# Layer 1 gather staging: buffer count, its semaphores and the scratch placement around it

A Trainium2 kernel in raw Bass, reviewed for correctness before it was run.

## The reference

~~~python
import numpy as np
import jax
import jax.numpy as jnp
def _softmax(x, axis=-1):
    return jax.nn.softmax(x, axis=axis)
def _gelu(x):
    return jax.nn.gelu(x, approximate=True)
def _silu(x):
    return jax.nn.silu(x)
def _sigmoid(x):
    return jax.nn.sigmoid(x)
def _layernorm(x, axis=-1, eps=1e-05):
    m = jnp.mean(x, axis=axis, keepdims=True)
    v = jnp.var(x, axis=axis, keepdims=True)
    return (x - m) / jnp.sqrt(v + eps)
def _scatter_add(tgt, idx, src, axis=0):
    return tgt.at[idx].add(src)
def _segment_sum(src, seg, n):
    return jax.ops.segment_sum(src, seg, n)
kernel_name = 'mk_cond_resid_d4_seqx_r8_10d49c'
def setup_inputs(seed: int=0):
    np.random.seed(seed)
    _w = jnp.asarray
    def _rec_inputs():
        import jax
        import jax.numpy as jnp
        _rk = jax.random.key(seed)
        x = 7.22e-05 + 1 * jax.random.normal(jax.random.fold_in(_rk, 1), (128, 32, 128), jnp.float32)
        _lenS = 32 - jax.random.randint(jax.random.fold_in(_rk, 7), (128,), 0, max(1, 32 // 4) + 1, jnp.int32)
        _lenS2 = 32 - jax.random.randint(jax.random.fold_in(_rk, 8), (128,), 0, max(1, 32 // 4) + 1, jnp.int32)
        cond_8 = -0.104238 + 1.01173 * jax.random.normal(jax.random.fold_in(_rk, 11), (128, 8), jnp.float32)
        return (x, cond_8)
    x, cond_8 = _rec_inputs()
    def _L0_cond_setup():
        import jax, jax.numpy as jnp
        import numpy as np
        TOP_K = 2
        NUM_MOE_LAYERS = 12
        def _gemma_mlp(x, gate_w, up_w, down_w):
            g = jnp.einsum('bsh,hi->bsi', x, gate_w)
            u = jnp.einsum('bsh,hi->bsi', x, up_w)
            return jnp.einsum('bsi,ih->bsh', jax.nn.gelu(g, approximate=True) * u, down_w)
        key = jax.random.key(seed)
        ks = jax.random.split(key, 8)
        B, S, H, I, E = (32, 32, 128, 512, 8)
        std = 0.02
        return {'x': jax.random.normal(ks[0], (B, S, H), jnp.float32), 'router_logits': jax.random.normal(ks[1], (B, E), jnp.float32), 'skill_gate': jax.random.normal(ks[2], (E, H, I), jnp.float32) * std, 'skill_up': jax.random.normal(ks[3], (E, H, I), jnp.float32) * std, 'skill_down': jax.random.normal(ks[4], (E, I, H), jnp.float32) * std, 'shared_gate': jax.random.normal(ks[5], (H, I), jnp.float32) * std, 'shared_up': jax.random.normal(ks[6], (H, I), jnp.float32) * std, 'shared_down': jax.random.normal(ks[7], (I, H), jnp.float32) * std}
    _L0_cond_all = _L0_cond_setup()
    _L0_cond_in = {k: v for k, v in _L0_cond_all.items() if k in ('skill_gate', 'skill_up', 'skill_down', 'shared_gate', 'shared_up', 'shared_down')}
    del _L0_cond_all
    def _L1_cond_setup():
        import jax, jax.numpy as jnp
        import numpy as np
        R = 16
        ALPHA = 32.0
        SCALING = ALPHA / R
        key = jax.random.key(seed)
        ks = jax.random.split(key, 6)
        B, T, C, O, E = (16, 1500, 128, 128, 8)
        x = jax.random.normal(ks[0], (B, T, C), dtype=jnp.float32)
        w = jax.random.uniform(ks[1], (B, E), dtype=jnp.float32)
        W_base = jax.random.normal(ks[2], (O, C), dtype=jnp.float32) * 0.02
        b_base = jax.random.normal(ks[3], (O,), dtype=jnp.float32) * 0.02
        As = jax.random.normal(ks[4], (E, R, C), dtype=jnp.float32) * 0.02
        Bs = jax.random.normal(ks[5], (E, O, R), dtype=jnp.float32) * 0.02
        return {'x': x, 'w': w, 'W_base': W_base, 'b_base': b_base, 'As': As, 'Bs': Bs}
    _L1_cond_all = _L1_cond_setup()
    _L1_cond_in = {k: v for k, v in _L1_cond_all.items() if k in ('W_base', 'b_base', 'As', 'Bs')}
    del _L1_cond_all
    def _L2_cond_setup():
        import jax, jax.numpy as jnp
        import numpy as np
        key = jax.random.key(seed)
        k1, k2, k3, k4, k5 = jax.random.split(key, 5)
        B, N, T, O, G = (32, 32, 128, 128, 8)
        x = jax.random.normal(k1, (B, N, T), dtype=jnp.float32)
        y = jax.random.uniform(k2, (B, G), dtype=jnp.float32)
        weight = jax.random.normal(k3, (G, O, T), dtype=jnp.float32) * (1.0 / np.sqrt(T))
        mask = jax.random.uniform(k4, (O, T), dtype=jnp.float32)
        bias = jax.random.normal(k5, (O,), dtype=jnp.float32)
        return {'x': x, 'y': y, 'weight': weight, 'mask': mask, 'bias': bias}
    _L2_cond_all = _L2_cond_setup()
    _L2_cond_in = {k: v for k, v in _L2_cond_all.items() if k in ('weight', 'mask', 'bias')}
    del _L2_cond_all
    def _L3_cond_setup():
        import jax, jax.numpy as jnp
        import numpy as np
        B, S, D = (16, 256, 128)
        E, H = (8, 256)
        key = jax.random.key(seed)
        ks = jax.random.split(key, 8)
        scale = 0.02
        x = jax.random.normal(ks[0], (B, S, D), dtype=jnp.float32)
        opcode_onehot = jax.random.uniform(ks[1], (B, E), dtype=jnp.float32)
        W_up = jax.random.normal(ks[2], (E, H, D), dtype=jnp.float32) * scale
        b_up = jnp.zeros((E, H), dtype=jnp.float32)
        W_gate = jax.random.normal(ks[3], (E, H, D), dtype=jnp.float32) * scale
        b_gate = jnp.zeros((E, H), dtype=jnp.float32)
        W_down = jax.random.normal(ks[4], (E, D, H), dtype=jnp.float32) * scale
        b_down = jnp.zeros((E, D), dtype=jnp.float32)
        return {'x': x, 'opcode_onehot': opcode_onehot, 'W_up': W_up, 'b_up': b_up, 'W_gate': W_gate, 'b_gate': b_gate, 'W_down': W_down, 'b_down': b_down}
    _L3_cond_all = _L3_cond_setup()
    _L3_cond_in = {k: v for k, v in _L3_cond_all.items() if k in ('W_up', 'b_up', 'W_gate', 'b_gate', 'W_down', 'b_down')}
    del _L3_cond_all
    return {'x': x, 'cond_8': cond_8, 'L0_cond_skill_gate': _L0_cond_in['skill_gate'], 'L0_cond_skill_up': _L0_cond_in['skill_up'], 'L0_cond_skill_down': _L0_cond_in['skill_down'], 'L0_cond_shared_gate': _L0_cond_in['shared_gate'], 'L0_cond_shared_up': _L0_cond_in['shared_up'], 'L0_cond_shared_down': _L0_cond_in['shared_down'], 'L1_cond_W_base': _L1_cond_in['W_base'], 'L1_cond_b_base': _L1_cond_in['b_base'], 'L1_cond_As': _L1_cond_in['As'], 'L1_cond_Bs': _L1_cond_in['Bs'], 'L2_cond_weight': _L2_cond_in['weight'], 'L2_cond_mask': _L2_cond_in['mask'], 'L2_cond_bias': _L2_cond_in['bias'], 'L3_cond_W_up': _L3_cond_in['W_up'], 'L3_cond_b_up': _L3_cond_in['b_up'], 'L3_cond_W_gate': _L3_cond_in['W_gate'], 'L3_cond_b_gate': _L3_cond_in['b_gate'], 'L3_cond_W_down': _L3_cond_in['W_down'], 'L3_cond_b_down': _L3_cond_in['b_down']}
def reference(x, cond_8, L0_cond_skill_gate, L0_cond_skill_up, L0_cond_skill_down, L0_cond_shared_gate, L0_cond_shared_up, L0_cond_shared_down, L1_cond_W_base, L1_cond_b_base, L1_cond_As, L1_cond_Bs, L2_cond_weight, L2_cond_mask, L2_cond_bias, L3_cond_W_up, L3_cond_b_up, L3_cond_W_gate, L3_cond_b_gate, L3_cond_W_down, L3_cond_b_down):
    import jax
    import jax.numpy as jnp
    def _L0_cond_ref(x, router_logits, skill_gate, skill_up, skill_down, shared_gate, shared_up, shared_down):
        import jax, jax.numpy as jnp
        import numpy as np
        TOP_K = 2
        NUM_MOE_LAYERS = 12
        def _gemma_mlp(x, gate_w, up_w, down_w):
            g = jnp.einsum('bsh,hi->bsi', x, gate_w)
            u = jnp.einsum('bsh,hi->bsi', x, up_w)
            return jnp.einsum('bsi,ih->bsh', jax.nn.gelu(g, approximate=True) * u, down_w)
        B = x.shape[0]
        E = skill_gate.shape[0]
        rw = jax.nn.softmax(router_logits.astype(jnp.float32), axis=-1)
        w, sel = jax.lax.top_k(rw, TOP_K)
        w = w / w.sum(axis=-1, keepdims=True)
        w = w.astype(x.dtype)
        scale = 1.0 / NUM_MOE_LAYERS
        w = scale * w + (1.0 - scale) * jax.lax.stop_gradient(w)
        dense_w = jnp.zeros((B, E), x.dtype).at[jnp.arange(B)[:, None], sel].add(w)
        def step(acc, params):
            g, u, d, we = params
            return (acc + we[:, None, None] * _gemma_mlp(x, g, u, d), None)
        out, _ = jax.lax.scan(step, jnp.zeros_like(x), (skill_gate, skill_up, skill_down, dense_w.T))
        out = out + _gemma_mlp(x, shared_gate, shared_up, shared_down)
        return out
    def _L1_cond_ref(x, w, W_base, b_base, As, Bs):
        import jax, jax.numpy as jnp
        import numpy as np
        R = 16
        ALPHA = 32.0
        SCALING = ALPHA / R
        out = jnp.einsum('btc,oc->bto', x, W_base) + b_base
        h = jnp.einsum('btc,erc->bter', x, As)
        lora = jnp.einsum('bter,eor,be->bto', h, Bs, w)
        return out + lora * SCALING
    def _L2_cond_ref(x, y, weight, mask, bias):
        import jax, jax.numpy as jnp
        import numpy as np
        masked_w = weight * mask[None, :, :]
        w_bot = jnp.einsum('bg,got->bot', y, masked_w)
        return jnp.einsum('bnt,bot->bno', x, w_bot) + bias
    def _L3_cond_ref(x, opcode_onehot, W_up, b_up, W_gate, b_gate, W_down, b_down):
        import jax, jax.numpy as jnp
        import numpy as np
        B, S, D = (16, 256, 128)
        E, H = (8, 256)
        expert = jnp.argmax(opcode_onehot, axis=-1)
        wu, bu = (W_up[expert], b_up[expert])
        wg, bg = (W_gate[expert], b_gate[expert])
        wd, bd = (W_down[expert], b_down[expert])
        up = jnp.einsum('bsd,bhd->bsh', x, wu) + bu[:, None, :]
        gate = jnp.einsum('bsd,bhd->bsh', x, wg) + bg[:, None, :]
        hidden = jax.nn.silu(up) * gate
        out = jnp.einsum('bsh,bdh->bsd', hidden, wd) + bd[:, None, :]
        return out
    x = x + _L0_cond_ref(x, cond_8, L0_cond_skill_gate, L0_cond_skill_up, L0_cond_skill_down, L0_cond_shared_gate, L0_cond_shared_up, L0_cond_shared_down)
    x = x + _L1_cond_ref(x, cond_8, L1_cond_W_base, L1_cond_b_base, L1_cond_As, L1_cond_Bs)
    x = x + _L2_cond_ref(x, cond_8, L2_cond_weight, L2_cond_mask, L2_cond_bias)
    x = x + _L3_cond_ref(x, cond_8, L3_cond_W_up, L3_cond_b_up, L3_cond_W_gate, L3_cond_b_gate, L3_cond_W_down, L3_cond_b_down)
    return x
_drawn_inputs = setup_inputs
def setup_inputs(seed=0):
    import zlib
    import numpy as np
    out = dict(_drawn_inputs(seed))
    spreads = {'L3_cond_b_up': (0.0, 0.8), 'L3_cond_b_gate': (0.0, 0.8), 'L3_cond_b_down': (0.0, 2.0)}
    factors = {'L0_cond_skill_gate': 7.062,
     'L0_cond_skill_up': 7.011,
     'L0_cond_skill_down': 6.989,
     'L0_cond_shared_gate': 5.311,
     'L0_cond_shared_up': 5.221,
     'L0_cond_shared_down': 5.211,
     'L1_cond_b_base': 10.36,
     'L3_cond_W_up': 2.813,
     'L3_cond_W_gate': 2.747,
     'L3_cond_W_down': 2.717}
    for name, (base, spread) in spreads.items():
        noise = np.random.default_rng([zlib.crc32(name.encode()), seed]).standard_normal(out[name].shape)
        drawn = base * np.exp(spread * noise) if base else spread * noise
        out[name] = jnp.asarray(drawn.astype(out[name].dtype))
    for name, factor in factors.items():
        out[name] = (out[name] * factor).astype(out[name].dtype)
    return out
~~~

## The kernel before

This version deadlocked:

~~~text
DeadlockException: Deadlock detected!
simulate(): machine quiescent with 17 timeline(s) still parked — deadlock:
  core 0 I-1057: parked on SemWait { wait: SyncWait { sync_type: semaphore, id: 168, ant_name: Some("l1_hs"), wait_mode: sem_ge_imm, wait_value: Some(1), wait_reg: None }, receive_overhead_ns: 8 }
  core 0 I-1059: parked on DeviceAcquire { device: Engine { engine: Activation, component: WAIT_STAGE }, role: OTHER, parts: DeviceParts { mask: 65535, mode: 0 } }
  core 0 I-1061: parked on DeviceAcquire { device: Engine { engine: Activation, component: WAIT_STAGE }, role: OTHER, parts: DeviceParts { mask: 65535, mode: 0 } }
  core 0 I-1063: parked on DeviceAcquire { device: Engine { engine: Activation, component: WAIT_STAGE }, role: OTHER, parts: DeviceParts { mask: 65535, mode: 0 } }
  core 0 I-1065: parked on DeviceAcquire { device: Engine { engine: Activation, component: WAIT_STAGE }, role: OTHER, parts: DeviceParts { mask: 65535, mode: 0 } }
  core 0 I-1698: parked on SemWait { wait: SyncWait { sync_type: semaphore, id: 167, ant_name: Some("l1_a"), wait_mode: sem_ge_imm, wait_value: Some(1), wait_reg: None }, receive_overhead_ns: 7 }
  core 0 I-1700: parked on DeviceAcquire { device: Engine { engine: DVE, component: WAIT_STAGE }, role: OTHER, parts: DeviceParts { mask: 65535, mode: 0 } }
  core 0 I-1702: parked on DeviceAcquire { device: Engine { engine: DVE, component: WAIT_STAGE }, role: OTHER, parts: DeviceParts { mask: 65535, mode: 0 } }
[cut]
~~~

Parts that the change does not touch are left out, as marked.

~~~python
from contextlib import ExitStack
import numpy as np
import concourse.bass as bass
from concourse import mybir
ALU = mybir.AluOpType
ACT = mybir.ActivationFunctionType
AX_X = mybir.AxisListType.X
F32 = mybir.dt.float32
F32R = mybir.dt.float32r
BF16 = mybir.dt.bfloat16
I32 = mybir.dt.int32
POOL = (mybir.EngineType.Pool,)
PE = (mybir.EngineType.PE,)
SP = (mybir.EngineType.SP,)
P = 128
B, S, F = 128, 32, 128
E, I0, I3, R = 8, 512, 256, 16
TOPK, LAYERS = 2, 12
TB = P // S
TB_SHIFT = TB.bit_length() - 1
T0 = (B * TOPK + E * (TB - 1)) // TB
T3 = (B + E * (TB - 1)) // TB
N0, N3 = T0 * TB, T3 * TB
G = 16
NG = B // G
# ... lines 26 to 28 left out
ZC = 4
SC = S // ZC
LOADC = 4
CREDIT = 2
C_ID, C_U, C_ONE, C_B = 0, 128, 256, 384
C_DESC = 385
C_IOTA = C_DESC + E
C_T4 = C_IOTA + N0
C_ZC = C_T4 + 72
C_Y = C_ZC + ZC
C_END = C_Y + 3
W_PART = (0, 0, 1, 1, 0, 2)
Y_PART = (0, 1, 0, 1, 2, 0)
KY = E * len(W_PART)
# ... lines 43 to 46 left out
def constants():
    c = np.zeros((P, C_END), np.float32)
    p = np.arange(P)
    c[:, C_ID:C_ID + P] = np.eye(P)
    c[:, C_U:C_U + P] = p[:, None] < p[None, :]
    c[:, C_ONE:C_ONE + P] = 1
    c[:, C_B] = p
    c[:, C_DESC:C_DESC + E] = E - np.arange(E)
    c[:, C_IOTA:C_IOTA + N0] = np.arange(N0)
    c[:, C_T4:C_T4 + 72] = TB * np.arange(72)
    c[:, C_ZC:C_ZC + ZC] = np.arange(ZC)
    for row in range(KY):
        for half in (0, 64):
            c[half + row, C_Y + Y_PART[row // E]] = 1
    return c
def build(nc, consts_d, cond_d, xt_d, w0_d, w1_d, cond_er_d, b1_d, w2_d, mask_d, condt_d, b2_d, w3_d, b3_d, out_d):
    z_d = nc.dram_tensor("layer0_slots", (N0 * S, F), F32, kind="Internal").ap()
    w2_split = nc.dram_tensor("layer2_weight_parts", (3, E, P, F), BF16, kind="Internal").ap()
    b3_split = nc.dram_tensor("layer3_bias_split", (2, P, E * B3 // P), F32, kind="Internal").ap()
    with ExitStack() as ctx:
        def sb(name, shape, dt=F32):
            return ctx.enter_context(nc.sbuf_tensor(name, shape, dt))
        def sem(name):
            return ctx.enter_context(nc.semaphore(name))
        SIZE_A, SIZE_B, SIZE_C, SIZE_D, SIZE_W = 98304, 32768, 16384, 24576, 24576
        SIZE_ALL = SIZE_A + SIZE_B + SIZE_C + SIZE_D + SIZE_W
        sb("arena", [P, SIZE_ALL // 4])
        A = nc.sbuf_base - SIZE_ALL
        RB = A + SIZE_A
        RC = RB + SIZE_B
        RD = RC + SIZE_C
        RW = RD + SIZE_D
        def at(name, offset, shape, dt=F32):
            return nc.alloc_sbuf_tensor_at(name, shape, dt, offset=offset)
        wx = at("expert_weights", A, [P, E, 2, W0], F32R)
        xt = at("x_hi_lo", RB, [P, B, 2, S], F32R)
        xraw = at("x_raw", RC, [P, B, S])
        res = at("residual", RC, [P, B, S])
        ws = at("shared_weights", RD, [P, 2, W0], F32R)
        stage = at("weight_stage", RD + 12288, [P, 2, W0])
        gt = at("gelu_out", RW, [P, 2, 512])
        h = at("hidden", RW + 4096, [P, 2, 512])
        hh = at("hidden_hi", RW + 8192, [P, 2, 512], F32R)
        hl = at("hidden_lo", RW + 12288, [P, 2, 512], F32R)
        xs = at("tile_x", RW + 16384, [P, 2, 2, TB, S], F32R)
        ysb = at("tile_out", RW + 18432, [P, 2, 2, F])
        cmp_t = at("tile_compare", RW + 20480, [P, E, 72])
        sel0 = at("slot_onehot0", RW + 22784, [P, N0], BF16)
        sel3 = at("slot_onehot3", RW + 23360, [P, N3], BF16)
        before3 = at("slot_before3", RW + 23680, [P, N3], BF16)
        wstk = at("w2_stack", A + 49152, [64 + KY, F // 2, F], BF16)
        wbot = at("w_bot", A + 65536, [P, B, F])
        gath = at("gathered", RB, [P, 2, 2, SC * F])
        w2raw = at("w2_raw", RD, [P, E, F])
        w2p = at("w2_parts", RD + 4096, [P, 3, E, F], BF16)
        mask = at("mask", RD + 12288, [P, F])
        w1raw = at("w1_raw", RD + 12800, [P, 3 * F])
        er_raw = at("cond_er_raw", RD + 14336, [P, B])
        yraw = at("cond_t_raw", RD + 14848, [P, B])
        yp = at("cond_t_parts", RD + 15360, [P, 3, B], BF16)
        ysum = at("cond_t_sum", RD + 16128, [P, B])
        b3raw = at("b3_raw", RD + 16896, [P, E * B3 // P])
        b3h = at("b3_hi", RD + 17408, [P, E * B3 // P], F32R)
        b3l = at("b3_lo", RD + 17920, [P, E * B3 // P], F32R)
        x1 = at("x1", RW, [P, 3, 512])
        x1h = at("x1_hi", RW + 6144, [P, 3, 512], F32R)
        x1l = at("x1_lo", RW + 12288, [P, 3, 512], F32R)
        hsh = at("adapter_hi", RW + 18432, [P, 2, 512], F32R)
        hsl = at("adapter_lo", RD + 18432, [P, 2, 512], F32R)
        w3raw = at("w3_raw", RW + 18432, [P, 2, W3])
        hs = at("adapter_h", RB + 30720, [P, 512])
        w3 = at("w3_hi_lo", A, [P, E, 2, W3], F32R)
        x3t = at("x3_hi_lo", A + 49152, [P, B, 2, S], F32R)
        b3 = at("b3_rows", RD, [2, E, B3], F32R)
        st = at("silu_out", RW, [P, 2, I3])
        h3 = at("hidden3", RW + 2048, [P, 2, I3])
        h3h = at("hidden3_hi", RW + 4096, [P, 2, I3], F32R)
        h3l = at("hidden3_lo", RW + 6144, [P, 2, I3], F32R)
        xs3 = at("tile_x3", RW + 8192, [P, 2, 2, TB, S], F32R)
        osb = at("tile_out3", RW + 10240, [P, 2, 2, F])
        yres3 = at("tile_rest3", RW + 12288, [P, 2, F])
        kc = sb("constants", [P, C_END])
        kb = sb("constants_bf16", [P, 257], BF16)
        ident = kc[:, C_ID:C_ID + P]
        before = kb[:, 0:P]
        ones = kb[:, P:2 * P]
        batch = kb[:, 2 * P:2 * P + 1]
        ident_r = sb("identity_zero_identity", [P, 3 * P], F32R)
        ones_r = sb("ones_r", [2, P], F32R)
        cond = sb("cond", [P, E])
        rt = sb("route_scratch", [P, 24, E])
        oh = sb("onehots", [P, 2, E])
# ... lines 139 to 144 left out
        pos = sb("pos", [P, 3])
        idx = sb("gather_rows", [P, ZC, 2], I32)
        rw = sb("rw", [P, 2])
        wt = sb("top_weights", [P, 2])
        sc = sb("scalars", [P, 8])
        batch0 = sb("slot_batch0", [1, N0], I32)
        batch3 = sb("slot_batch3", [1, N3], I32)
        expert0 = sb("tile_expert0", [1, 72], I32)
        expert3 = sb("tile_expert3", [1, 40], I32)
        row3 = sb("slot_row3", [1, N3], I32)
        tmp3 = sb("slot_tmp3", [1, 2, N3])
        w1 = sb("w1_hi_lo", [P, 2, 3 * F], F32R)
        er = sb("cond_er", [P, B])
        ystk = sb("cond_stack", [P, B], BF16)
        yres = sb("tile_rest", [P, 2, F])
        b1 = sb("b1", [P, 1])
        b2 = sb("b2", [P, 1])
        ps = ctx.enter_context(nc.psum_tensor("ps", [P, 8, 512], F32))
        def bank(n, width=512):
            return ps[:, n, 0:width]
        def dbank(n, start=0, end=F):
            return ps[:, bass.ds(n, 1), start:end].rearrange("p a n -> p (a n)")
        def gen_out(n):
            return F // 2 * (n % 2) + 4 * (n // 2)
        ld_c = sem("ld_constants")
        ld_x = [sem(f"ld_x{i}") for i in range(LOADC)]
        ld_w = [sem(f"ld_stage{i}") for i in range(2)]
        stage_free = sem("stage_free")
        ld_late = sem("ld_late")
        ld_g = [sem(f"ld_gather{i}") for i in range(2)]
        ld_w3 = [sem(f"ld_w3{i}") for i in range(2)]
        route = sem("route_step")
        late = sem("late_step")
        exp_done = sem("exp_done")
        max_done = sem("max_done")
        pair_done = sem("pair_done")
        rank_done = sem("rank_done")
        sel_done = sem("sel_done")
        slots_done = sem("slots_done")
        tables = sem("tables_done")
        consts_done = sem("consts_done")
        x_hi = sem("x_hi")
        x_lo = sem("x_lo")
        ws_hi = sem("ws_hi")
        ws_lo = sem("ws_lo")
        wx_hi = sem("wx_hi")
        wx_lo = sem("wx_lo")
        sh_gate, sh_up, sh_gelu, sh_mul, sh_hi, sh_lo, sh_down, sh_out = (
            sem("sh_" + n) for n in ("gate", "up", "gelu", "mul", "hi", "lo", "down", "out"))
        (m_xs, m_gate, m_up, m_gelu, m_mul, m_turn, m_hi, m_lo, m_down, m_rest, m_out) = (
            sem("moe_" + n) for n in ("xs", "gate", "up", "gelu", "mul", "turn", "hi", "lo", "down", "rest", "out"))
# ... lines 196 to 200 left out
        gen_mm, gen_act, gen_dve = sem("gen_mm"), sem("gen_act"), sem("gen_dve")
        mix1, mix2, wt_done = sem("mix1"), sem("mix2"), sem("wt_done")
        (l_turn, l_x1, l_x1h, l_x1l, l_a, l_hs, l_hsh, l_hsl, l_o, l_x2) = (
            sem("l1_" + n) for n in ("turn", "x1", "x1h", "x1l", "a", "hs", "hsh", "hsl", "o", "x2"))
        b3_hi, b3_lo, b3_rows = sem("b3_hi"), sem("b3_lo"), sem("b3_rows")
        w3_hi, w3_lo = sem("w3_hi"), sem("w3_lo")
# ... lines 207 to 213 left out
        def _(sp):
# ... lines 215 to 225 left out
            with sp.Fori(0, E // 2) as i:
                for half in range(2):
                    e = 2 * i + half
                    sp.wait_ge(stage_free, e + 1)
                    if half == 1:
                        sp.wait_ge(ws_lo, 1)
                    sp.dma_start(stage[:, 1 - half, :], w0_d[bass.ds(e, 1)].rearrange("a p n -> p (a n)")).then_inc(
                        ld_w[1 - half], 16)
            sp.wait_ge(wx_lo, E)
# ... lines 235 to 238 left out
            with sp.Fori(0, T0 // 2) as i:
                sp.wait_ge(m_out, finished(2 * i + 1))
                for half in range(2):
                    sp.dma_start(z_d[bass.ds(2 * P * i + P * half, P), :],
                                 ysb[:, bass.ds(i % 2, 1), half, :].rearrange("p a n -> p (a n)")).then_inc(z_done, 16)
                sp.wait_ge(z_done, 16 * 2 * (i + 1))
                sp.sem_inc(z_free, 1)
# ... lines 246 to 269 left out
            def store(i, parity, count):
                sp.wait_ge(e_out, finished(2 * i + 1))
                _, rows = nc.values_load_multi_w_load_instructions(
                    row3[0:1, bass.ds(2 * TB * i, 2 * TB)], engines=SP, min_val=0, max_val=N3 - 1,
                    skip_runtime_bounds_check_because="the table holds a permutation of the rows")
                for half in range(2):
                    for q in range(TB):
                        sp.dma_start(out_d[bass.ds(rows[TB * half + q], 1)].rearrange("a s f -> (a s) f"),
                                     osb[q * S:(q + 1) * S, parity, half, :]).then_inc(out_pair[parity], 16)
            per = 16 * 2 * TB
# ... lines 280 to 288 left out
        def _(pool):
            pool.sem_inc(m_up, CREDIT)
            pool.sem_inc(stage_free, 1)
            for g in range(2, NG):
                pool.wait_ge(x_hi, g + 1)
                pool.wait_ge(x_lo, g)
                pool.tensor_tensor(xt[:, g * G:(g + 1) * G, 1, :], xraw[:, g * G:(g + 1) * G, :],
                                   xt[:, g * G:(g + 1) * G, 0, :].bitcast(F32), ALU.subtract).then_inc(x_lo, 1)
            with pool.Fori(0, E // 2) as i:
                for half in range(2):
                    e = 2 * i + half
                    pool.wait_ge(wx_hi, e + 1)
                    pool.tensor_tensor(wx[:, bass.ds(e, 1), 1, :].rearrange("p a n -> p (a n)"), stage[:, 1 - half, :],
                                       wx[:, bass.ds(e, 1), 0, :].rearrange("p a n -> p (a n)").bitcast(F32),
                                       ALU.subtract).then_inc(wx_lo, 1)
                    pool.wait_ge(wx_lo, e + 1)
                    pool.sem_inc(stage_free, 1)
            pool.wait_ge(tables, 2)
            pool.wait_ge(x_lo, NG)
            def bring(dst, src, table, i, used, ready):
                _, rows = nc.values_load_multi_w_load_instructions(
                    table[0:1, bass.ds(2 * TB * i, 2 * TB)], engines=POOL, min_val=0, max_val=B - 1,
                    skip_runtime_bounds_check_because="the table holds batches")
                for half in range(2):
                    pool.wait_ge(used, reusable(2 * i + half))
                    for q in range(TB):
                        last = pool.tensor_copy(dst[:, half, :, q, :],
                                                src[:, bass.ds(rows[TB * half + q], 1), :, :].rearrange("p a k s -> p (a k) s"))
                    last.then_inc(ready, 1)
            with pool.Fori(0, T0 // 2) as i:
                bring(xs, xt, batch0, i, m_up, m_xs)
            pool.wait_ge(z_done, 16 * T0)
            z_rows = z_d.rearrange("(n s) f -> n (s f)", s=SC)
            for c in range(ZC):
                if c >= 2:
                    pool.wait_ge(l_turn, 2 * (c - 1))
                for k in range(TOPK):
                    pool.indirect_dma_start(gath[:, c % 2, k, :], None, z_rows,
                                            bass.IndirectOffsetOnAxis(ap=idx[:, c, k:k + 1], axis=0)).then_inc(ld_g[c % 2], 16)
            for g in range(-2, NG):
                if g + 2 < NG:
                    n = g + 2
                    pool.wait_ge(l_x1h, n + 1)
                    pool.tensor_tensor(x1l[:, n % 3, :], x1[:, n % 3, :], x1h[:, n % 3, :].bitcast(F32), ALU.subtract).then_inc(l_x1l, 1)
                if 0 <= g + 1 < NG:
                    n = g + 1
                    pool.wait_ge(l_hsh, n + 1)
                    pool.tensor_tensor(hsl[:, n % 2, :], hs[:, :], hsh[:, n % 2, :].bitcast(F32), ALU.subtract).then_inc(l_hsl, 1)
            for n in range(NG):
                pool.wait_ge(q_hi, n + 1)
                pool.tensor_tensor(x3t[:, n * G:(n + 1) * G, 1, :], x1[:, n % 2, :].rearrange("p (b s) -> p b s", s=S),
                                   x3t[:, n * G:(n + 1) * G, 0, :].bitcast(F32), ALU.subtract).then_inc(q_lo, 1)
                pool.wait_ge(w3_hi, n + 1)
                pool.tensor_tensor(w3[:, n, 1, :], w3raw[:, n % 2, :], w3[:, n, 0, :].bitcast(F32), ALU.subtract).then_inc(w3_lo, 1)
            pool.sem_inc(e_in, CREDIT)
            pool.wait_ge(q_lo, NG)
            with pool.Fori(0, T3 // 2) as i:
                bring(xs3, x3t, batch3, i, e_in, e_xs)
        @block.scalar
        def _(act):
# ... lines 349 to 367 left out
            def expert_hi(e, buf, count):
                act.wait_ge(ld_w[buf], 16 * count)
                act.copy(wx[:, bass.ds(e, 1), 0, :].rearrange("p a n -> p (a n)"), stage[:, buf, :]).then_inc(wx_hi, 1)
            def sh_act(g, last, e, buf, count):
                for c in range(4):
                    if not (last and c == 3):
                        sh_gelu_chunk(4 * g + c + 1, (c + 1) % 4)
                    sh_hi_chunk(4 * g + c, c)
                    if c == 1 and e is not None:
                        expert_hi(e, buf, count)
            sh_gelu_chunk(0, 0)
            sh_act(0, False, 0, 1, 1)
            expert_hi(1, 0, 2)
            with act.Fori(0, (NG - 2) // 2) as i:
                sh_act(2 * i + 1, False, 2 * i + 2, 1, i + 2)
                sh_act(2 * i + 2, False, 2 * i + 3, 0, i + 3)
            sh_act(NG - 1, True, None, 0, 0)
            def gelu(t, par):
                act.wait_ge(m_gate, t + 1)
# ... lines 387 to 390 left out
                act.wait_ge(m_down, reusable(t))
                act.copy(hh[:, par, :], bank(4 + par)).then_inc(m_hi, 1)
            def rest(t, par):
                act.wait_ge(m_down, finished(t))
                act.wait_ge(m_out, reusable(t))
                act.copy(yres[:, par, :], ps[:, 6 + par, F:2 * F]).then_inc(m_rest, 1)
            gelu(0, 0)
            gelu(1, 1)
            hi(0, 0)
            with act.Fori(0, T0 // 2 - 1) as i:
                for par in range(2):
                    gelu(2 * i + 2 + par, par)
                    hi(2 * i + 1 + par, 1 - par)
                    rest(2 * i + par, par)
            hi(T0 - 1, 1)
            rest(T0 - 2, 0)
            rest(T0 - 1, 1)
            act.wait_ge(ld_late, 16 * 6)
            act.copy(w1[:, 0, :], w1raw[:, :]).then_inc(w1_hi, 1)
            act.copy(b3h[:, :], b3raw[:, :]).then_inc(b3_hi, 1)
            def mix_first(c):
                act.wait_ge(ld_g[c % 2], 32 * (c // 2 + 1))
                act.activation(gath[:, c % 2, 0, :], gath[:, c % 2, 0, :], ACT.Copy, scale=wt[:, 0:1]).then_inc(mix1, 1)
            act.wait_ge(wt_done, 1)
            for g in range(-3, NG - 1):
                if g + 3 < NG and (g + 3) % 2 == 0:
                    mix_first((g + 3) // 2)
                if 0 <= g + 2 < NG:
                    n = g + 2
                    act.wait_ge(l_x1, n + 1)
                    if n >= 3:
                        act.wait_ge(l_o, n - 2)
                    act.copy(x1h[:, n % 3, :], x1[:, n % 3, :]).then_inc(l_x1h, 1)
                if 0 <= g + 1 < NG:
                    n = g + 1
                    act.wait_ge(l_hs, n + 1)
                    if n >= 2:
                        act.wait_ge(l_o, n - 1)
                    act.copy(hsh[:, n % 2, :], hs[:, :]).then_inc(l_hsh, 1)
            act.activation(sc[:, 7:8], kc[:, 0:1], ACT.Silu)
            act.wait_ge(l_hsl, NG)
            for n in range(0, F // 4, 2):
                act.wait_ge(gen_mm, n + 1)
                act.copy(wbot[:, :, gen_out(n):gen_out(n) + 4].rearrange("p b o -> p o b"),
# ... lines 435 to 465 left out
        def _(dve):
# ... lines 467 to 476 left out
            step(dve.tensor_reduce(sc[:, 0:1], cond[:, :], AX_X, ALU.max))
            dve.tensor_scalar(sc[:, 1:2], sc[:, 0:1], -1.0, None, ALU.mult).then_inc(max_done, 1)
            dve.tensor_copy(ident_r[:, 0:P], ident).then_inc(consts_done, 1)
            dve.tensor_scalar(ident_r[:, P:2 * P], ident, 0.0, None, ALU.mult).then_inc(consts_done, 1)
            dve.tensor_copy(ident_r[:, 2 * P:3 * P], ident).then_inc(consts_done, 1)
            dve.tensor_copy(ones_r[:, :], kc[0:2, C_ONE:C_ONE + P]).then_inc(consts_done, 1)
            step(dve.tensor_copy(kb[:, :], kc[:, C_U:C_U + 257]))
# ... lines 484 to 493 left out
            step(dve.tensor_scalar(oh[:, 1, :], desc, sc[:, 4:5], None, ALU.is_equal))
            dve.tensor_tensor(pair[:, 0:E], oh[:, 0, :], oh[:, 1, :], ALU.add).then_inc(pair_done, 1)
            dve.tensor_copy(pair[:, E:2 * E], oh[:, 0, :]).then_inc(pair_done, 1)
            dve.memset(scan[:, :, :, 0:E], 0.0).then_inc(pair_done, 1)
# ... lines 498 to 522 left out
            def route_slots():
# ... lines 524 to 528 left out
                dve.scalar_tensor_tensor(out=sel0[:, :], in0=iota, scalar=pos[:, 1:2], in1=sel0[:, :],
                                         op0=ALU.is_equal, op1=ALU.add).then_inc(sel_done, 1)
                dve.tensor_scalar(sel3[:, :], iota[:, 0:N3], pos[:, 2:3], None, ALU.is_equal).then_inc(sel_done, 1)
                dve.tensor_scalar(before3[:, :], iota[:, 0:N3], pos[:, 2:3], None, ALU.is_gt).then_inc(sel_done, 1)
            def route_experts():
                t4 = kc[0:1, C_T4:C_T4 + 72]
# ... lines 535 to 539 left out
            def route_tables():
# ... lines 541 to 548 left out
                for k in range(TOPK):
                    dve.scalar_tensor_tensor(out=idx[:, :, k], in0=pos[:, k:k + 1].to_broadcast([P, ZC]), scalar=float(ZC),
                                             in1=kc[:, C_ZC:C_ZC + ZC], op0=ALU.mult, op1=ALU.add).then_inc(tables, 1)
            def sh_mul_chunk(n, c):
                dve.wait_ge(sh_up, n + 1)
                dve.wait_ge(sh_gelu, finished(n))
                dve.wait_ge(sh_lo, reusable(n))
                dve.tensor_tensor(h[:, c % 2, :], gt[:, c % 2, :], bank(2 * (c % 2) + 1), ALU.mult).then_inc(sh_mul, 1)
            def sh_lo_chunk(n, c):
                dve.wait_ge(sh_hi, n + 1)
                dve.tensor_tensor(hl[:, c % 2, :], h[:, c % 2, :], hh[:, c % 2, :].bitcast(F32), ALU.subtract).then_inc(sh_lo, 1)
            def sh_result(g):
                dve.wait_ge(sh_down, finished(4 * g + 3))
                cols = res[:, g * G:(g + 1) * G, :].rearrange("p b s -> p (b s)")
                dve.tensor_tensor(cols, bank(4 + g % 2), xraw[:, g * G:(g + 1) * G, :].rearrange("p b s -> p (b s)"),
                                  ALU.add).then_inc(sh_out, 1)
            sh_mul_chunk(0, 0)
            for g in range(NG):
# ... lines 567 to 585 left out
            step(dve.reciprocal(sc[:, 6:7], sc[:, 5:6]))
            step(dve.tensor_scalar(rw[:, :], rw[:, :], sc[:, 6:7], None, ALU.mult))
            step(dve.tensor_scalar(rt[:, 13, 0:2], rw[:, :], 1.0 / LAYERS, None, ALU.mult))
            dve.scalar_tensor_tensor(out=wt[:, :], in0=rw[:, :], scalar=1.0 - 1.0 / LAYERS, in1=rt[:, 13, 0:2],
                                     op0=ALU.mult, op1=ALU.add).then_inc(wt_done, 1)
            def mul(t, par):
                dve.wait_ge(m_up, finished(t))
                dve.wait_ge(m_gelu, t + 1)
                dve.wait_ge(m_turn, reusable(t))
                dve.tensor_tensor(h[:, par, :], gt[:, par, :], bank(2 * par + 1), ALU.mult).then_inc(m_mul, 1)
            def lo(t, par):
                dve.wait_ge(m_hi, t + 1)
                dve.tensor_tensor(hl[:, par, :], bank(4 + par), hh[:, par, :].bitcast(F32), ALU.subtract).then_inc(m_lo, 1)
            def result(i, par):
                t = 2 * i + par
                dve.wait_ge(m_rest, finished(t))
                dve.tensor_tensor(ysb[:, bass.ds(i % 2, 1), par, :].rearrange("p a n -> p (a n)"), yres[:, par, :],
                                  bank(6 + par, F), ALU.add).then_inc(m_out, 1)
            mul(0, 0)
            mul(1, 1)
# ... lines 606 to 621 left out
            dve.wait_ge(ld_late, 16 * 6)
            dve.tensor_scalar(er[:, :], er_raw[:, :], 2.0, None, ALU.mult).then_inc(er_done, 1)
            dve.wait_ge(w1_hi, 1)
            dve.tensor_tensor(w1[:, 1, :], w1raw[:, :], w1[:, 0, :].bitcast(F32), ALU.subtract).then_inc(w1_lo, 1)
            late_step(dve.tensor_tensor(w2raw[:, :, :], w2raw[:, :, :], mask[:, None, :].to_broadcast([P, E, F]), ALU.mult))
            for k in range(3):
                ins = dve.tensor_copy(w2p[:, k, :, :], w2raw[:, :, :])
                if k == 2:
                    ins.then_inc(w2_parts, 3)
                else:
                    late_step(ins)
                    late_step(dve.tensor_tensor(w2raw[:, :, :], w2raw[:, :, :], w2p[:, k, :, :], ALU.subtract))
            for k in range(3):
                late_step(dve.tensor_copy(yp[:, k, :], yraw[:, :]))
                if k < 2:
                    late_step(dve.tensor_tensor(yraw[:, :], yraw[:, :], yp[:, k, :], ALU.subtract))
            late_step(dve.tensor_scalar(ysum[:, :], yp[:, 0, :], kc[:, C_Y:C_Y + 1], None, ALU.mult))
            late_step(dve.scalar_tensor_tensor(out=ysum[:, :], in0=yp[:, 1, :], scalar=kc[:, C_Y + 1:C_Y + 2], in1=ysum[:, :],
                                               op0=ALU.mult, op1=ALU.add))
            dve.scalar_tensor_tensor(out=ystk[:, :], in0=yp[:, 2, :], scalar=kc[:, C_Y + 2:C_Y + 3], in1=ysum[:, :],
                                     op0=ALU.mult, op1=ALU.add).then_inc(y_stk, 1)
            dve.wait_ge(b3_hi, 1)
            dve.tensor_tensor(b3l[:, :], b3raw[:, :], b3h[:, :].bitcast(F32), ALU.subtract).then_inc(b3_lo, 1)
            def mix(c):
                dve.wait_ge(mix1, c + 1)
                dve.scalar_tensor_tensor(out=gath[:, c % 2, 0, :], in0=gath[:, c % 2, 1, :], scalar=wt[:, 1:2],
                                         in1=gath[:, c % 2, 0, :], op0=ALU.mult, op1=ALU.add).then_inc(mix2, 1)
            def cols(g):
                return res[:, :, 4 * g:4 * g + 4].rearrange("p b s -> p s b")
            def grp(ap):
                return ap.rearrange("p (s b) -> p s b", s=4)
            for g in range(-3, NG):
                if g + 3 < NG and (g + 3) % 2 == 0:
                    mix((g + 3) // 2)
                if 0 <= g + 2 < NG:
                    n = g + 2
                    dve.wait_ge(l_turn, n + 1)
                    if n >= 3:
                        dve.wait_ge(l_x1l, n - 2)
                        dve.wait_ge(l_x2, n - 2)
                    dve.tensor_tensor(grp(x1[:, n % 3, :]), grp(bank(n % 2)), cols(n), ALU.add).then_inc(l_x1, 1)
                if 0 <= g + 1 < NG:
                    n = g + 1
                    dve.wait_ge(l_a, n + 1)
                    if n >= 1:
                        dve.wait_ge(l_hsl, n)
                    dve.tensor_tensor(grp(hs[:, :]), grp(bank(2 + n % 2)), er[:, None, :].to_broadcast([P, 4, B]), ALU.mult).then_inc(l_hs, 1)
                if g >= 0:
                    dve.wait_ge(l_o, g + 1)
                    dve.scalar_tensor_tensor(out=cols(g), in0=grp(bank(4 + g % 2)), scalar=b1[:, 0:1], in1=grp(x1[:, g % 3, :]),
                                             op0=ALU.add, op1=ALU.add).then_inc(l_x2, 1)
            dve.wait_ge(l_hsl, NG)
            for n in range(1, F // 4, 2):
# ... lines 675 to 678 left out
            for n in range(NG):
# ... lines 680 to 682 left out
                dve.scalar_tensor_tensor(out=x1[:, n % 2, :], in0=bank(n % 4), scalar=b2[:, 0:1],
                                         in1=res[:, n * G:(n + 1) * G, :].rearrange("p b s -> p (b s)"),
                                         op0=ALU.add, op1=ALU.add).then_inc(q_x3, 1)
            def mul3(t, par):
                dve.wait_ge(e_silu, t + 1)
                dve.wait_ge(e_turn, reusable(t))
                dve.tensor_tensor(h3[:, par, :], st[:, par, :], ps[:, par, I3:2 * I3], ALU.mult).then_inc(e_mul, 1)
            def lo3(t, par):
                dve.wait_ge(e_hi, t + 1)
                dve.tensor_tensor(h3l[:, par, :], bank(2 + par, I3), h3h[:, par, :].bitcast(F32), ALU.subtract).then_inc(e_lo, 1)
            def result3(i, par):
                dve.wait_ge(e_rest, finished(2 * i + par))
                dve.tensor_tensor(osb[:, bass.ds(i % 2, 1), par, :].rearrange("p a n -> p (a n)"), yres3[:, par, :],
                                  dbank(2 * (i % 2) + par + 4), ALU.add).then_inc(e_out, 1)
            mul3(0, 0)
            mul3(1, 1)
# ... lines 699 to 710 left out
        def _(pe):
# ... lines 712 to 730 left out
            def sh_down_(g, par, n, c):
# ... lines 732 to 735 left out
                split_product(bank(4 + par), w, (hh[:, c % 2, :], hl[:, c % 2, :]), start=c == 0, stop=c == 3).then_inc(sh_down, 1)
            def sh_pe(g, par, last):
                for c in range(4):
                    if c < 2:
# ... lines 740 to 756 left out
            def experts(table, start, count):
                _, e = nc.values_load_multi_w_load_instructions(
                    table[0:1, bass.ds(start, count)], engines=PE, min_val=0, max_val=E - 1,
                    skip_runtime_bounds_check_because="the table holds experts")
                return e
            def both_products(out, x, w, e, inner, start, last_stop):
                halves = out.rearrange("p (k n) -> p k n", k=2)
                for c in range(inner // P):
                    down = w[:, bass.ds(e, 1), :, 2 * inner + c * P:2 * inner + (c + 1) * P].rearrange("p a k n -> p (a k) n")
                    for n, v in enumerate(x):
                        last = pe.matmul(halves, v[:, c * P:(c + 1) * P], down, start=start and c == 0 and n == 0,
                                         stop=last_stop and c == inner // P - 1 and n == 1, skip_group_check=True)
                return last
            def weights(w, e, k, a, b):
                return w[:, bass.ds(e, 1), k, a:b].rearrange("p a n -> p (a n)")
            def gate_up(t, par, e):
                pe.wait_ge(m_xs, t + 1)
# ... lines 774 to 778 left out
            def turn(t, par):
                pe.wait_ge(m_mul, finished(t))
                pe.wait_ge(m_lo, reusable(t))
                for c in range(4):
                    last = pe.transpose(bank(4 + par)[:, c * P:(c + 1) * P], h[:, par, c * P:(c + 1) * P], ident)
                last.then_inc(m_turn, 1)
            def down(t, par, e):
                pe.wait_ge(m_lo, finished(t))
# ... lines 787 to 795 left out
            with pe.Fori(0, T0 // 2 - 1) as i:
                e = experts(expert0, 2 * i, 4)
                for par in range(2):
                    gate_up(2 * i + 2 + par, par, e[2 + par])
                    turn(2 * i + 1 + par, 1 - par)
                    down(2 * i + par, par, e[par])
            e0, e1 = experts(expert0, T0 - 2, 2)
            turn(T0 - 1, 1)
            down(T0 - 2, 0, e0)
            down(T0 - 1, 1, e1)
            pe.wait_ge(m_out, finished(T0 - 1))
            pe.wait_ge(w1_lo, 1)
            A_, WB, BB = ([w1[:, k, n * F:(n + 1) * F] for k in range(2)] for n in range(3))
            for g in range(-2, NG):
                if g + 2 < NG:
                    n = g + 2
                    pe.wait_ge(mix2, n // 2 + 1)
                    if n >= 2:
                        pe.wait_ge(l_x1, n - 1)
                    for s in range(4):
                        col = (4 * (n % 2) + s) * F
                        last = pe.transpose(bank(n % 2)[:, s * P:(s + 1) * P], gath[:, n // 2 % 2, 0, col:col + F], ident)
                    last.then_inc(l_turn, 1)
                if 0 <= g + 1 < NG:
                    n = g + 1
                    pe.wait_ge(l_x1l, n + 1)
                    if n >= 2:
                        pe.wait_ge(l_hs, n - 1)
                    split_product(bank(2 + n % 2), A_, (x1h[:, n % 3, :], x1l[:, n % 3, :])).then_inc(l_a, 1)
                if g >= 0:
                    if g >= 2:
                        pe.wait_ge(l_x2, g - 1)
                    split_product(bank(4 + g % 2), WB, (x1h[:, g % 3, :], x1l[:, g % 3, :]), stop=False)
                    pe.wait_ge(l_hsl, g + 1)
                    split_product(bank(4 + g % 2), BB, (hsh[:, g % 2, :], hsl[:, g % 2, :]), start=False).then_inc(l_o, 1)
            pe.wait_ge(w2_stack, 16 * 2 * len(W_PART))
            pe.wait_ge(y_stk, 1)
            pe.wait_ge(l_x2, NG)
            for n in range(0, F // 4, 2):
                if n >= 8:
                    pe.wait_ge(gen_act, n // 2 - 3)
                    pe.wait_ge(gen_dve, n // 2 - 3)
                for k in range(4):
                    for half in range(2):
                        row = 64 * half
                        last = pe.matmul(ps[:, (n + half) % 8, k * B:(k + 1) * B], wstk[row:row + KY, 2 * n + k, :],
                                         ystk[row:row + KY, :], start=True, stop=True)
                last.then_inc(gen_mm, 2)
            pe.wait_ge(gen_act, F // 8)
            pe.wait_ge(gen_dve, F // 8)
            for n in range(NG):
                if n >= 4:
                    pe.wait_ge(q_x3, n - 3)
                for k in range(G):
                    b = n * G + k
                    last = pe.matmul(ps[:, n % 4, k * S:(k + 1) * S], wbot[:, b, :], res[:, b, :], start=True, stop=True)
                last.then_inc(q_mm, 1)
            def gate_up3(t, par, ybank, e):
                pe.wait_ge(e_xs, t + 1)
# ... lines 855 to 860 left out
                split_product(bank(par), x, w, stop=False)
                pe.matmul(bank(par), ones_r[:, :], b3[:, bass.ds(e, 1), 0:2 * I3].rearrange("p a n -> p (a n)"),
                          start=False, stop=True).then_inc(e_in, 1)
            def turn3(t, par):
                pe.wait_ge(e_mul, finished(t))
                pe.wait_ge(e_lo, reusable(t))
                for c in range(2):
                    last = pe.transpose(bank(2 + par)[:, c * P:(c + 1) * P], h3[:, par, c * P:(c + 1) * P], ident)
                last.then_inc(e_turn, 1)
            def down3(t, par, ybank, e):
                pe.wait_ge(e_lo, finished(t))
                both_products(dbank(ybank, 0, 2 * F), (h3h[:, par, :], h3l[:, par, :]), w3, e, I3, False, False)
                pe.matmul(dbank(ybank), ones_r[:, :], b3[:, bass.ds(e, 1), 2 * I3:B3].rearrange("p a n -> p (a n)"),
                          start=False, stop=True, skip_group_check=True).then_inc(e_down, 1)
            pe.wait_ge(q_x3, NG)
# ... lines 876 to 894 left out
def kernel(**inputs):
# ... lines 896 to 909 left out
    rows[:, 0:KY] = _np.tile(cond.T, (KY // E, 1))
# ... lines 911 to 927 left out
    args = [nc.dram_tensor(k, a.shape, _mybir.dt.from_np(a.dtype), kind="ExternalInput").ap() for k, a in arrays.items()]
    args.append(nc.dram_tensor("out", (N3, S, F), _mybir.dt.float32, kind="ExternalOutput").ap())
# ... lines 930 to 933 left out
~~~

## The change

The layer 0 expert outputs are gathered from DRAM in four chunks per top-k choice, mixed by the routing weights, transposed and added to the residual for layer 1. The change gives each of the four chunks its own SBUF buffer and its own load semaphore, so the Pool engine can issue all eight gathers at once and go straight on to its share of the layer 1 pipeline. The larger buffer takes all of region RB, so the adapter scratch `hs` moves to the start of region A, which is idle after layer 0.

~~~diff
--- before.py
+++ after.py
@@ -95,9 +95,9 @@
         sel3 = at("slot_onehot3", RW + 23360, [P, N3], BF16)
         before3 = at("slot_before3", RW + 23680, [P, N3], BF16)
         wstk = at("w2_stack", A + 49152, [64 + KY, F // 2, F], BF16)
         wbot = at("w_bot", A + 65536, [P, B, F])
-        gath = at("gathered", RB, [P, 2, 2, SC * F])
+        gath = at("gathered", RB, [P, ZC, TOPK, SC * F])
         w2raw = at("w2_raw", RD, [P, E, F])
         w2p = at("w2_parts", RD + 4096, [P, 3, E, F], BF16)
         mask = at("mask", RD + 12288, [P, F])
         w1raw = at("w1_raw", RD + 12800, [P, 3 * F])
@@ -113,9 +113,9 @@
         x1l = at("x1_lo", RW + 12288, [P, 3, 512], F32R)
         hsh = at("adapter_hi", RW + 18432, [P, 2, 512], F32R)
         hsl = at("adapter_lo", RD + 18432, [P, 2, 512], F32R)
         w3raw = at("w3_raw", RW + 18432, [P, 2, W3])
-        hs = at("adapter_h", RB + 30720, [P, 512])
+        hs = at("adapter_h", A, [P, 512])
         w3 = at("w3_hi_lo", A, [P, E, 2, W3], F32R)
         x3t = at("x3_hi_lo", A + 49152, [P, B, 2, S], F32R)
         b3 = at("b3_rows", RD, [2, E, B3], F32R)
         st = at("silu_out", RW, [P, 2, I3])
@@ -170,9 +170,9 @@
         ld_x = [sem(f"ld_x{i}") for i in range(LOADC)]
         ld_w = [sem(f"ld_stage{i}") for i in range(2)]
         stage_free = sem("stage_free")
         ld_late = sem("ld_late")
-        ld_g = [sem(f"ld_gather{i}") for i in range(2)]
+        ld_g = [sem(f"ld_gather{i}") for i in range(ZC)]
         ld_w3 = [sem(f"ld_w3{i}") for i in range(2)]
         route = sem("route_step")
         late = sem("late_step")
         exp_done = sem("exp_done")
@@ -319,13 +319,11 @@
                 bring(xs, xt, batch0, i, m_up, m_xs)
             pool.wait_ge(z_done, 16 * T0)
             z_rows = z_d.rearrange("(n s) f -> n (s f)", s=SC)
             for c in range(ZC):
-                if c >= 2:
-                    pool.wait_ge(l_turn, 2 * (c - 1))
                 for k in range(TOPK):
-                    pool.indirect_dma_start(gath[:, c % 2, k, :], None, z_rows,
-                                            bass.IndirectOffsetOnAxis(ap=idx[:, c, k:k + 1], axis=0)).then_inc(ld_g[c % 2], 16)
+                    pool.indirect_dma_start(gath[:, c, k, :], None, z_rows,
+                                            bass.IndirectOffsetOnAxis(ap=idx[:, c, k:k + 1], axis=0)).then_inc(ld_g[c], 16)
             for g in range(-2, NG):
                 if g + 2 < NG:
                     n = g + 2
                     pool.wait_ge(l_x1h, n + 1)
@@ -408,10 +406,10 @@
             act.wait_ge(ld_late, 16 * 6)
             act.copy(w1[:, 0, :], w1raw[:, :]).then_inc(w1_hi, 1)
             act.copy(b3h[:, :], b3raw[:, :]).then_inc(b3_hi, 1)
             def mix_first(c):
-                act.wait_ge(ld_g[c % 2], 32 * (c // 2 + 1))
-                act.activation(gath[:, c % 2, 0, :], gath[:, c % 2, 0, :], ACT.Copy, scale=wt[:, 0:1]).then_inc(mix1, 1)
+                act.wait_ge(ld_g[c], 16 * TOPK)
+                act.activation(gath[:, c, 0, :], gath[:, c, 0, :], ACT.Copy, scale=wt[:, 0:1]).then_inc(mix1, 1)
             act.wait_ge(wt_done, 1)
             for g in range(-3, NG - 1):
                 if g + 3 < NG and (g + 3) % 2 == 0:
                     mix_first((g + 3) // 2)
@@ -643,10 +641,10 @@
             dve.wait_ge(b3_hi, 1)
             dve.tensor_tensor(b3l[:, :], b3raw[:, :], b3h[:, :].bitcast(F32), ALU.subtract).then_inc(b3_lo, 1)
             def mix(c):
                 dve.wait_ge(mix1, c + 1)
-                dve.scalar_tensor_tensor(out=gath[:, c % 2, 0, :], in0=gath[:, c % 2, 1, :], scalar=wt[:, 1:2],
-                                         in1=gath[:, c % 2, 0, :], op0=ALU.mult, op1=ALU.add).then_inc(mix2, 1)
+                dve.scalar_tensor_tensor(out=gath[:, c, 0, :], in0=gath[:, c, 1, :], scalar=wt[:, 1:2],
+                                         in1=gath[:, c, 0, :], op0=ALU.mult, op1=ALU.add).then_inc(mix2, 1)
             def cols(g):
                 return res[:, :, 4 * g:4 * g + 4].rearrange("p b s -> p s b")
             def grp(ap):
                 return ap.rearrange("p (s b) -> p s b", s=4)
@@ -813,9 +811,9 @@
                     if n >= 2:
                         pe.wait_ge(l_x1, n - 1)
                     for s in range(4):
                         col = (4 * (n % 2) + s) * F
-                        last = pe.transpose(bank(n % 2)[:, s * P:(s + 1) * P], gath[:, n // 2 % 2, 0, col:col + F], ident)
+                        last = pe.transpose(bank(n % 2)[:, s * P:(s + 1) * P], gath[:, n // 2, 0, col:col + F], ident)
                     last.then_inc(l_turn, 1)
                 if 0 <= g + 1 < NG:
                     n = g + 1
                     pe.wait_ge(l_x1l, n + 1)
~~~

## The check

The check is the build for the chip, then a run in the instruction-level simulator with its race detector on. The run must end, and the outputs must be finite and agree with the reference within bounds. The ways it can end:

A. it passes
B. a data race: two accesses to the same memory (SBUF, PSUM or DRAM) that nothing orders, a PSUM bank conflict among them
C. a semaphore race: a wait that different increments can meet, or an increment or clear that is not ordered with a wait and can change what the wait sees
D. deadlock or hang: instructions wait on each other for ever, whether the build finds the cycle, the simulator stops, or the run times out
E. NaN or inf turns up in an output or on the way
F. wrong values: finite, but they differ from the reference by more than the check allows
G. a read of memory that was never written or still holds another tile's data, or an access out of bounds
H. the build refuses the kernel: no space, an operand or instruction that the hardware rules do not allow, or a check of the builder such as low-precision accumulation
I. the chip stops the program with an error

## The review, before the run

**The old cycle.** Pool waited for `l_turn` ≥ 4 before gathering chunk 3. PE could supply only `l_turn` = 2 before blocking on `pe.wait_ge(l_x1l, n + 1)` for n=0. Pool produces `l_x1l` only after its gather loop, so the two blocked each other. The new gather loop has no wait on PE.

**Is there a second cycle in layer 1?** The per-engine program orders are:
- PE: T0; T1, A0; T2, A1, O0; T3, A2, O1; T4, A3, O2.
- DVE: mix0; x1_0; mix1, x1_1, hs0; x1_2, hs1, x2_0; mix2, x1_3, hs2, x2_1.
- Act: mix_first0; x1h0; mix_first1, x1h1, hsh0; x1h2, hsh1; mix_first2, x1h3, hsh2.
- Pool: x1l0; x1l1, hsl0; x1l2, hsl1; x1l3, hsl2.

O0 needs `l_hsl` 1, which follows x1l1 and hsh0; neither needs O0. T4 needs `mix2` 3 and `l_x1` 3; mix_first2 comes after hsh1, which is free by then. x1_3 needs `l_x1l` 1 and `l_x2` 1, both earlier. x1h3 and hsh2 need `l_o` 1, also earlier. The pattern then repeats. Act's range ends at g=6 with hsh7, and Pool's last work is hsl7, also at g=6. No cycle remains.

**Space.** SC is 8, so one buffer is 4096 bytes, and 4 × 2 × 4096 = 32768 = `SIZE_B`. It fits exactly and now covers the old `hs` bytes, which is why `hs` had to move.

**Gather over `xt`.** Chunks 2 and 3 now land on batches 64 to 127 of `xt`. After the hi/lo split, its readers are PE in the shared MLP and Pool in `bring`. Pool passes `pool.wait_ge(z_done, 16 * T0)` first. 35 iterations of two stores give 70 × 16, so the wait means every store has landed. That follows `m_out`, the down products and every earlier read.

**Semaphores.** Each `ld_g[c]` receives two DMAs of 16 and is waited for at `16 * TOPK` = 32. No partial count can satisfy the wait. DVE is ordered after the DMA through `mix1`, and PE through `mix2`. Two more semaphores are harmless with reported ids near 168.

**Indices.** Pool, Act, DVE and PE all use `c`, or `n // 2`, in 0..3. The column `(4 * (n % 2) + s) * F` selects sequence position 4n+s, which matches `cols(n)`.

**`hs` at A.** The earlier owner is `wx` expert 0. DVE first writes `hs` after `l_a` ≥ 1, behind all of PE's layer 0 products. The later owner is `w3[:, 0, 0, :]`. Both Act and DVE run `wait_ge(l_hsl, NG)` before later work, and `w3raw` overlaps `hsh`, so its load belongs after layer 1. `wstk` starts at A+49152 and does not touch it. Within the loop, `dve.wait_ge(l_hsl, n)` protects the single buffer.

**Rings and banks.** `x1` reuse waits on `l_x1l` and `l_x2` at n-2. `x1h` waits on `l_o` n-2, and `hsh` on `l_o` n-1. Banks 0/1, 2/3 and 4/5 are guarded by `l_x1`, `l_hs` and `l_x2`. All are safe.

**After layer 1.** `wbot` covers RB, but its generation matmuls start after `pe.wait_ge(l_x2, NG)`, when `gath` is dead. `gen_act` and `gen_dve` reach 16 each. Bank reuse at n ≥ 8 waits for n//2-3, which is the copy of the bank's previous contents. `x3t` groups 4 to 7 overwrite `wbot` batches 0 to 31 only after layer 2 has used them.

**Numerics.** The hi/lo splits and mixing arithmetic are unchanged.

**Least trusted place.** Everything behind the first `A_` product did not run in the deadlocked version. The SP waits before the `b3` and `w3raw` loads, which overlap `hsl` and `hsh`, are not shown.

A 0.70, B 0.09, C 0.02, D 0.07, E 0.01, F 0.06, G 0.02, H 0.02, I 0.01

Forecast: A.

## The result

The version passed the check.

## Why

**The old cycle.** In Pool's code the gather loop stands before the layer 1 loop that increments `l_x1l`. At c = 3 it waited with `pool.wait_ge(l_turn, 2 * (c - 1))`, that is for 4. In PE's code the order is transpose 0, then transpose 1, then at g = -1 `pe.wait_ge(l_x1l, n + 1)` for n = 0; transposes 2 and 3 come later. PE could therefore give `l_turn` only 2 while it waited for Pool, and Pool waited for 4. The printed lines fit this: DVE is parked on `l1_a` ≥ 1 and Act on `l1_hs` ≥ 1, both downstream of PE's first `A_` product. No Pool or PE line is among those printed, so that half comes from the code. The new gather loop contains no wait, and the new run ended.

**Why the wait could go.** It kept chunk c + 2 from landing on a buffer that PE was still transposing. With `[P, ZC, TOPK, SC * F]` no chunk buffer is used twice. Removing the wait while keeping `c % 2` would have let chunks 2 and 3 overwrite chunks 0 and 1 with nothing in between (not run).

**Semaphores.** All eight gathers may now be in flight together. Each `ld_g[c]` receives 2 × 16, and `act.wait_ge(ld_g[c], 16 * TOPK)` waits for exactly 32, so only both complete gathers can meet it. With two shared semaphores, increments from chunk 2 could have helped to meet chunk 0's wait. With four semaphores and the old threshold `32 * (c // 2 + 1)`, chunk 2 would have waited for 64 where only 32 ever come (neither run).

**Memory under the larger buffer.** The size is 4 × 2 × 8 × 128 × 4 = 32768 bytes, exactly `SIZE_B`. Chunks 2 and 3 now cover batches 64 to 127 of `xt`. The line `pool.wait_ge(z_done, 16 * T0)` stands before the gathers: 35 trips × 2 stores × 16 = 1120 = 16 × 70. Those stores follow `m_out`, hence every layer 0 product and every copy out of `xt`.

**The move of `hs`.** At its old place, `RB + 30720`, `hs` would have shared its 2048 bytes with the second half of `gath[:, 3, 1, :]`. Through `l_a` and `l_x1l`, DVE's first write of `hs` follows the issue of that gather, but nothing makes it wait until the gather has landed, so leaving it there would have been a race (not run). At `A` the previous owner is `wx`. DVE writes `hs` only after `dve.wait_ge(l_a, n + 1)`, and PE's `A_` product follows its last read of `wx`. The next owner is `w3`; `act.wait_ge(l_hsl, NG)` and `dve.wait_ge(l_hsl, NG)` stand after the layer 1 loops on both engines.

**Indices.** All four users changed together. PE's `n // 2` runs over 0..3 for n = 0..7. Had PE kept `n // 2 % 2`, groups 4 to 7 would have transposed chunks 0 and 1 again (not run).

**Not settled.** The run does not show which edit is needed by itself, nor how near the outputs came to the bounds. Some SP loads into overlapping regions are in lines left out above; for those the clean run is the only evidence.

## On a chip

The eight gathers are now issued from Pool with no wait between them, and the Trainium skill's "Debugging Trainium Hangs" lists too many descriptors for the SBUF carveout on the Pool queue as a cause of hangs. Nothing shown says whether the simulator models that limit, and no chip run is shown.

## The review in hindsight

The forecast was right, and two steps decided it. The review wrote out each engine's layer 1 program order and checked several waits of the first groups, including parts the deadlocked run never reached, such as O0 and T4. It also checked the last trip, ending Act at `hsh` 7 and Pool at `hsl` 7, so the pattern was closed at both ends.

The other step was to ask who owned each byte that changed hands. It counted the gather buffer at 32768 bytes and saw that this took the old `hs` bytes. It then found an ordering line for `hs` at `A` against both `wx` before and `w3` after.

It was open about the SP waits it could not see, and it left 0.30 for the endings other than a pass. One gap is small: it did not say what orders the writes of `idx` before the gathers read it. The change does not touch that order.

## What to carry to other kernels

When a wait for a free buffer is removed to break a deadlock, check that the buffer is really no longer reused, and that every user's index, the semaphore count and each wait's threshold changed with it. When DMAs that used to be spaced by a wait can all be in flight, give each buffer its own semaphore and wait for its full total. When a buffer grows inside a hand-placed arena, list what lived on the new bytes, and for anything that moved, find the line that orders it after the old owner and before the next.
